# A change to a kernel

A Trainium2 kernel in Tile for eight cores. Each change is traced through the code before it is run; then its result is given, and at the end why.

## The inputs

From the reference program:

~~~python
kernel_name = 'mk_seq_preln_d1_jaxref_r8_c4ad2c'
~~~

The reference program's inputs, by name, type and shape, before any split over the cores:

~~~text
L0_attn_x: bfloat16 [8, 512, 128]
L0_attn_Wq: bfloat16 [128, 16, 64]
L0_attn_bq: bfloat16 [16, 64]
L0_attn_Wk: bfloat16 [128, 16, 64]
L0_attn_bk: bfloat16 [16, 64]
L0_attn_Wv: bfloat16 [128, 16, 64]
L0_attn_bv: bfloat16 [16, 64]
L0_attn_Wo: bfloat16 [16, 64, 128]
L0_attn_bo: bfloat16 [128]
L0_attn_gamma: bfloat16 [128]
L0_attn_beta: bfloat16 [128]
L0_ffn_router_w: bfloat16 [64, 128]
L0_ffn_e_bias: bfloat16 [64]
L0_ffn_Wg: bfloat16 [64, 128, 64]
L0_ffn_Wu: bfloat16 [64, 128, 64]
L0_ffn_Wd: bfloat16 [64, 64, 128]
L0_ffn_SWg: bfloat16 [128, 128]
L0_ffn_SWu: bfloat16 [128, 128]
L0_ffn_SWd: bfloat16 [128, 128]
~~~

## The kernel

This version passes the check below. Lines that stand in the diff are not repeated here, as marked.

~~~python
import concourse.bass as bass
import concourse.tile as tile
from concourse import mybir
# ... lines 4 to 12 stand in the diff
    nc = tc.nc
    out = outs[0]
# ... lines 15 to 298 stand in the diff
~~~

## The check

Each version is built for the chip and then run in the instruction-level simulator with its race detector on. The run must end, and the outputs must be finite and agree with the reference within bounds. A version can fail by a data race, a semaphore race, a deadlock, NaN or inf, wrong values, a read of memory that it has not written, or a refusal by the build. The simulator fills memory that was never written with NaN and refuses most reads of bytes that still belong to an earlier tile. Tile gives a tile its slot at its first write; tiles of one tag take their slots in the order in which the code first writes them, while other ready work may be reordered; a deadlock over slots is found when the kernel is built.

## Change 1, to the kernel above

~~~diff
--- before.py
+++ after.py
@@ -4,9 +4,11 @@
 BF = mybir.dt.bfloat16
 F32 = mybir.dt.float32
 FH = mybir.dt.float16
+I32 = mybir.dt.int32
 ALU = mybir.AluOpType
 AF = mybir.ActivationFunctionType
 AX = mybir.AxisListType
+ET = mybir.EngineType
 def input_shard_spec():
     return {"L0_attn_x": (("core_a", "core_b", "hbm"), None, None)}
 def kernel(tc, ins, outs):
@@ -15,284 +17,411 @@
     I = {k[3:]: v for k, v in ins.items()}
     with tc.tile_pool(name="const", bufs=1) as const, tc.tile_pool(name="work", bufs=1) as work, \
             tc.tile_pool(name="rot", bufs=2) as rot:
-        xt = const.tile([128, 4, 128], BF, name="xt")
-        nc.sync.dma_start(out=xt[:], in_=I["attn_x"].rearrange("b (p t) d -> p (b t) d", t=4))
-        wq = const.tile([128, 1024], BF, name="wq")
-        nc.scalar.dma_start(out=wq[:], in_=I["attn_Wq"].rearrange("d h k -> d (h k)"))
-        wk = const.tile([128, 1024], BF, name="wk")
-        nc.sync.dma_start(out=wk[:], in_=I["attn_Wk"].rearrange("d h k -> d (h k)"))
-        bstk = const.tile([24, 128], BF, name="bstk")
-        for n, nm in enumerate(("attn_bq", "attn_bk", "attn_bv")):
-            nc.scalar.dma_start(out=bstk[8 * n:8 * n + 8, :], in_=I[nm].rearrange("(c h) k -> c (h k)", h=2))
-        wv = const.tile([128, 1024], BF, name="wv")
-        nc.sync.dma_start(out=wv[:], in_=I["attn_Wv"].rearrange("d h k -> d (h k)"))
-        wo = const.tile([128, 8, 128], BF, name="wo")
-        nc.sync.dma_start(out=wo[:], in_=I["attn_Wo"].rearrange("(c h) k d -> (h k) c d", h=2))
-        rwn = const.tile([64, 128], BF, name="rwn")
-        nc.sync.dma_start(out=rwn[:], in_=I["ffn_router_w"][:, :])
-        bc = {}
-        for nm, n in (("attn_bo", 128), ("attn_gamma", 128), ("attn_beta", 128), ("ffn_e_bias", 64)):
-            t = const.tile([128, n], BF, name="bc_" + nm)
-            nc.sync.dma_start(out=t[:], in_=I[nm][:].partition_broadcast(128))
-            bc[nm] = t
-        sg = const.tile([128, 128], BF, name="sg")
-        nc.sync.dma_start(out=sg[:], in_=I["ffn_SWg"][:, :])
-        su = const.tile([128, 128], BF, name="su")
-        nc.sync.dma_start(out=su[:], in_=I["ffn_SWu"][:, :])
-        sd = const.tile([128, 128], BF, name="sd")
-        nc.sync.dma_start(out=sd[:], in_=I["ffn_SWd"][:, :])
-        wg = const.tile([128, 64, 64], BF, name="wg")
-        wu = const.tile([128, 64, 64], BF, name="wu")
-        wd = const.tile([128, 32, 128], BF, name="wd")
-        for q in range(4):
-            e = slice(16 * q, 16 * q + 16)
-            nc.sync.dma_start(out=wg[:, e, :], in_=I["ffn_Wg"][e].rearrange("e h i -> h e i"))
-            nc.sync.dma_start(out=wu[:, e, :], in_=I["ffn_Wu"][e].rearrange("e h i -> h e i"))
-            nc.sync.dma_start(out=wd[:, 8 * q:8 * q + 8, :], in_=I["ffn_Wd"][e].rearrange("(c e) i h -> (e i) c h", e=2))
-        ident = const.tile([128, 128], BF, name="ident")
-        nc.gpsimd.memset(ident[:], 0.0)
-        nc.gpsimd.affine_select(out=ident[:], in_=ident[:], compare_op=ALU.not_equal, fill=1.0, base=0,
-                                pattern=[[-1, 128]], channel_multiplier=1)
-        identh = const.tile([128, 128], FH, name="identh")
-        nc.gpsimd.tensor_copy(out=identh[:], in_=ident[:])
-        identf = const.tile([128, 128], F32, name="identf")
-        nc.gpsimd.tensor_copy(out=identf[:], in_=ident[:])
-        epst = const.tile([128, 2], F32, name="epst")
-        nc.vector.memset(epst[:, 0:1], 1e-5)
-        nc.vector.memset(epst[:, 1:2], 1e-3)
-        V = const.tile([128, 4, 16, 65], FH, name="V")
-        nc.gpsimd.memset(V[:, :, :, 64:65], 1.0)
-        def layernorm_stats(src, eps, nm):
-            st = work.tile([128, 4, 6], F32, name="st_" + nm)
-            mv = work.tile([128, 4, 2], F32, name="mv_" + nm)
-            rs = work.tile([128, 4], F32, name="rs_" + nm)
-            for t in range(4):
-                nc.vector.bn_stats(out=st[:, t, :], in_=src[:, t, :])
-            for t in range(4):
-                nc.vector.bn_aggr(out=mv[:, t, :], in_=st[:, t, :])
-            nc.scalar.activation(out=rs[:], in_=mv[:, :, 1], func=AF.Sqrt, bias=epst[:, 0:1] if eps == 1e-5 else epst[:, 1:2])
-            nc.vector.reciprocal(out=rs[:], in_=rs[:])
-            return mv, rs
-        mv, rs = layernorm_stats(xt, 1e-5, "x")
-        h = const.tile([128, 4, 128], FH, name="h")
-        for t in range(4):
-            nc.vector.tensor_scalar(out=h[:, t, :], in0=xt[:, t, :], scalar1=mv[:, t, 0:1], scalar2=rs[:, t:t + 1],
-                                    op0=ALU.subtract, op1=ALU.mult)
-        hb = const.tile([128, 4, 128], F32, name="hb")
-        for t in range(4):
-            nc.gpsimd.tensor_scalar(out=hb[:, t, :], in0=xt[:, t, :], scalar1=mv[:, t, 0:1], scalar2=rs[:, t:t + 1],
-                                    op0=ALU.subtract, op1=ALU.mult)
-        nc.gpsimd.tensor_tensor(out=hb[:], in0=hb[:], in1=bc["attn_bo"][:].unsqueeze(1).to_broadcast([128, 4, 128]), op=ALU.add)
-        xb = const.tile([128, 4, 128], F32, name="xb")
-        nc.gpsimd.tensor_tensor(out=xb[:], in0=xt[:], in1=bc["attn_beta"][:].unsqueeze(1).to_broadcast([128, 4, 128]), op=ALU.add)
-        hT = const.tile([128, 512], FH, name="hT")
-        bT = const.tile([128, 24], F32, name="bT")
-        rwT = const.tile([128, 64], BF, name="rwT")
-        ctx = const.tile([128, 4, 16, 64], FH, name="ctx")
-        ctxT = const.tile([128, 8, 512], FH, name="ctxT")
-        rden = const.tile([128, 16, 4], F32, name="rden")
-        with tc.psum_pool(name="ps_s", bufs=3) as ps_s, tc.psum_pool(name="ps_o", bufs=2) as ps_o:
-            p = ps_o.tile([128, 512], FH, tag="o")
-            for t in range(4):
-                nc.tensor.transpose(p[:, 128 * t:128 * t + 128], h[:, t, :], identh[:])
-            nc.vector.tensor_copy(out=hT[:], in_=p[:])
-            p = ps_o.tile([128, 512], BF, tag="o")
-            nc.tensor.transpose(p[:, 0:24], bstk[:], ident[0:24, 0:24])
-            nc.vector.tensor_copy(out=bT[:], in_=p[:, 0:24])
-            nc.tensor.transpose(p[:, 64:128], rwn[:], ident[0:64, 0:64])
-            nc.vector.tensor_copy(out=rwT[:], in_=p[:, 64:128])
-            def qk(j):
-                ps = ps_s.tile([128, 2, 512], F32, tag="s")
-                Q = rot.tile([128, 512], FH, tag="Q")
-                K = rot.tile([128, 512], FH, tag="K")
-                nc.tensor.matmul(ps[:, 0, :], lhsT=wq[:, 128 * j:128 * j + 128], rhs=hT[:], start=True, stop=True)
-                nc.tensor.matmul(ps[:, 1, :], lhsT=wk[:, 128 * j:128 * j + 128], rhs=hT[:], start=True, stop=True)
-                nc.vector.tensor_scalar(out=Q[:], in0=ps[:, 0, :], scalar1=bT[:, j:j + 1], scalar2=None, op0=ALU.add)
-                if j == 0:
-                    nc.scalar.activation(out=K[:], in_=ps[:, 1, :], func=AF.Identity, bias=bT[:, 8 + j:9 + j])
-                else:
-                    nc.vector.tensor_scalar(out=K[:], in0=ps[:, 1, :], scalar1=bT[:, 8 + j:9 + j], scalar2=None, op0=ALU.add)
-                return Q, K
-            def scores(j, Q, K):
-                P = rot.tile([128, 4, 2, 512], BF, tag="P")
+        fin = const.tile([128, 4, 128], BF, name="fin")
+        with tc.manual_schedule(engines={ET.PE, ET.Activation, ET.DVE, ET.Pool}):
+            body(tc, nc, I, const, work, rot, fin)
+        every = const.tile([128, 8, 512], BF, name="every")
+        with tc.collective(replica_groups=[list(range(8))], shared_outs=[every[:]], sems=1) as cc:
+            (recv,) = cc.sems
+            inc = cc.remote_dma_broadcast_einops(every[:], fin[:].rearrange("p t d -> p (t d)"), remote_sem=recv,
+                                                 repeat="R p f -> S p R f")
+            cc.wait_inc(recv, inc, acquire=[every[:]])
+        nc.sync.dma_start(out=out.rearrange("r (p t) d -> p r (t d)", t=4), in_=every[:])
+def body(tc, nc, I, const, work, rot, fin):
+    V_, S_, P_, T_ = nc.vector, nc.scalar, nc.gpsimd, nc.tensor
+    def load(name, shape, src, eng=nc.sync):
+        t = const.tile(shape, BF, name=name)
+        eng.dma_start(out=t[:], in_=src)
+        return t
+    xt = load("xt", [128, 4, 128], I["attn_x"].rearrange("b (p t) d -> p (b t) d", t=4))
+    wk = load("wk", [128, 1024], I["attn_Wk"].rearrange("d h k -> d (h k)"))
+    wq = load("wq", [128, 1024], I["attn_Wq"].rearrange("d h k -> d (h k)"))
+    bstk = const.tile([24, 128], BF, name="bstk")
+    for n, nm in enumerate(("attn_bq", "attn_bk", "attn_bv")):
+        nc.sync.dma_start(out=bstk[8 * n:8 * n + 8, :], in_=I[nm].rearrange("(c h) k -> c (h k)", h=2))
+    wv = load("wv", [128, 1024], I["attn_Wv"].rearrange("d h k -> d (h k)"))
+    bc = {}
+    for nm, n in (("attn_bo", 128), ("attn_beta", 128), ("attn_gamma", 128), ("ffn_e_bias", 64)):
+        bc[nm] = load("bc_" + nm, [128, n], I[nm][:].partition_broadcast(128))
+    wo = load("wo", [128, 8, 128], I["attn_Wo"].rearrange("(c h) k d -> (h k) c d", h=2))
+    rwn = load("rwn", [64, 128], I["ffn_router_w"][:, :])
+    sg = load("sg", [128, 128], I["ffn_SWg"][:, :])
+    su = load("su", [128, 128], I["ffn_SWu"][:, :])
+    sd = load("sd", [128, 128], I["ffn_SWd"][:, :])
+    wg = const.tile([128, 64, 64], BF, name="wg")
+    wu = const.tile([128, 64, 64], BF, name="wu")
+    wd = const.tile([128, 32, 128], BF, name="wd")
+    for q in range(4):
+        e = slice(16 * q, 16 * q + 16)
+        nc.sync.dma_start(out=wg[:, e, :], in_=I["ffn_Wg"][e].rearrange("e h i -> h e i"))
+        nc.sync.dma_start(out=wu[:, e, :], in_=I["ffn_Wu"][e].rearrange("e h i -> h e i"))
+        nc.sync.dma_start(out=wd[:, 8 * q:8 * q + 8, :], in_=I["ffn_Wd"][e].rearrange("(c e) i h -> (e i) c h", e=2))
+    epst = const.tile([128, 2], F32, name="epst")
+    V_.memset(epst[:, 0:1], 1e-5)
+    V_.memset(epst[:, 1:2], 1e-3)
+    zero = const.tile([128, 512], BF, name="zero")
+    V_.memset(zero[:], 0.0)
+    pre = const.tile([128, 2], F32, name="pre")
+    S_.activation(out=pre[:], in_=epst[:], func=AF.Ln)
+    S_.activation(out=pre[:], in_=pre[:], func=AF.Exp)
+    ident = const.tile([128, 128], BF, name="ident")
+    P_.memset(ident[:], 0.0)
+    P_.affine_select(out=ident[:], in_=ident[:], compare_op=ALU.not_equal, fill=1.0, base=0,
+                     pattern=[[-1, 128]], channel_multiplier=1)
+    identh = const.tile([128, 128], FH, name="identh")
+    P_.tensor_copy(out=identh[:], in_=ident[:])
+    V = [[const.tile([128, 8, 65], FH, name=f"V{s}{n}") for n in range(2)] for s in range(4)]
+    for s in range(4):
+        for n in range(2):
+            P_.memset(V[s][n][:, :, 64:65], 1.0)
+    identf = const.tile([128, 128], F32, name="identf")
+    P_.tensor_copy(out=identf[:], in_=ident[:])
+    def stats(src, nt, nm):
+        st = work.tile([128, nt, 6], F32, name="st_" + nm)
+        mv = work.tile([128, nt, 2], F32, name="mv_" + nm)
+        for t in range(nt):
+            V_.bn_stats(out=st[:, t, :], in_=src[:, t, :])
+        for t in range(nt):
+            V_.bn_aggr(out=mv[:, t, :], in_=st[:, t, :])
+        return mv
+    def rsqrt_act(mv, nt, ei, nm):
+        rs = work.tile([128, nt], F32, name="rs_" + nm)
+        S_.activation(out=rs[:], in_=mv[:, :, 1], func=AF.Ln, bias=epst[:, ei:ei + 1])
+        S_.activation(out=rs[:], in_=rs[:], func=AF.Exp, scale=-0.5)
+        return rs
+    def rsqrt_newton(mv, nt, eps, nm):
+        v = work.tile([128, nt], F32, name="nv_" + nm)
+        a = work.tile([128, nt], F32, name="na_" + nm)
+        rs = work.tile([128, nt], F32, name="rs_" + nm)
+        V_.tensor_scalar(out=v[:], in0=mv[:, :, 1], scalar1=eps, scalar2=None, op0=ALU.add)
+        V_.tensor_scalar(out=a[:].bitcast(I32), in0=v[:].bitcast(I32), scalar1=1, scalar2=None, op0=ALU.logical_shift_right)
+        V_.tensor_scalar(out=rs[:].bitcast(I32), in0=a[:].bitcast(I32), scalar1=-1, scalar2=0x5f3759df, op0=ALU.mult, op1=ALU.add)
+        for _ in range(3):
+            V_.scalar_tensor_tensor(out=a[:], in0=rs[:], scalar=-0.5, in1=rs[:], op0=ALU.mult, op1=ALU.mult)
+            V_.tensor_tensor(out=a[:], in0=a[:], in1=v[:], op=ALU.mult)
+            V_.scalar_tensor_tensor(out=rs[:], in0=a[:], scalar=1.5, in1=rs[:], op0=ALU.add, op1=ALU.mult)
+        return rs
+    ps_x_cm = tc.psum_pool(name="ps_x", bufs=1)
+    ps_x = ps_x_cm.__enter__()
+    ps_a_cm = tc.psum_pool(name="ps_a", bufs=2)
+    ps_a = ps_a_cm.__enter__()
+    warm = ps_a.tile([128, 2, 512], F32, tag="s")
+    for _ in range(11):
+        T_.matmul(warm[:, 0, :], lhsT=zero[:, 0:128], rhs=zero[:], start=True, stop=True)
+    mv0 = stats(xt, 4, "x")
+    rs0 = rsqrt_act(mv0, 4, 0, "x")
+    h = const.tile([128, 4, 128], FH, name="h")
+    hT = const.tile([128, 512], FH, name="hT")
+    ph = ps_x.tile([128, 512], FH, tag="t")
+    for t in range(4):
+        V_.tensor_scalar(out=h[:, t, :], in0=xt[:, t, :], scalar1=mv0[:, t, 0:1], scalar2=rs0[:, t:t + 1],
+                         op0=ALU.subtract, op1=ALU.mult)
+        T_.transpose(ph[:, 128 * t:128 * t + 128], h[:, t, :], identh[:])
+    bT = const.tile([128, 24], F32, name="bT")
+    V_.tensor_copy(out=hT[:, 0:256], in_=ph[:, 0:256])
+    V_.tensor_copy(out=hT[:, 256:512], in_=ph[:, 256:512])
+    pb = ps_x.tile([128, 512], BF, tag="o")
+    T_.transpose(pb[:, 0:24], bstk[:], ident[0:24, 0:24])
+    V_.tensor_copy(out=bT[:], in_=pb[:, 0:24])
+    rwT = const.tile([128, 64], BF, name="rwT")
+    hb = const.tile([128, 4, 128], F32, name="hb")
+    for t in range(4):
+        P_.tensor_scalar(out=hb[:, t, :], in0=xt[:, t, :], scalar1=mv0[:, t, 0:1], scalar2=rs0[:, t:t + 1],
+                         op0=ALU.subtract, op1=ALU.mult)
+    P_.tensor_tensor(out=hb[:], in0=hb[:], in1=bc["attn_bo"][:].unsqueeze(1).to_broadcast([128, 4, 128]), op=ALU.add)
+    xb = const.tile([128, 4, 128], F32, name="xb")
+    P_.tensor_tensor(out=xb[:], in0=xt[:], in1=bc["attn_beta"][:].unsqueeze(1).to_broadcast([128, 4, 128]), op=ALU.add)
+    K = [const.tile([128, 512], FH, name=f"K{j}") for j in range(8)]
+    Q = {}
+    P = {}
+    ctx = {}
+    ctxT = [[const.tile([128, 256], FH, name=f"ctxT{u}{j}") for j in range(8)] for u in range(2)]
+    rden = const.tile([128, 16, 4], F32, name="rden")
+    sc = {}
+    def kproj(j, on_act=False):
+        ps = ps_a.tile([128, 512], F32, tag="p", name="pk")
+        T_.matmul(ps[:], lhsT=wk[:, 128 * j:128 * j + 128], rhs=hT[:], start=True, stop=True)
+        if on_act:
+            S_.activation(out=K[j][:], in_=ps[:], func=AF.Identity, bias=bT[:, 8 + j:9 + j])
+        else:
+            V_.tensor_scalar(out=K[j][:], in0=ps[:], scalar1=bT[:, 8 + j:9 + j], scalar2=None, op0=ALU.add)
+    def qproj(u, j):
+        ps = ps_a.tile([128, 512], F32, tag="p", name="pq")
+        T_.matmul(ps[:, 0:256], lhsT=wq[:, 128 * j:128 * j + 128], rhs=hT[:, 256 * u:256 * u + 256], start=True, stop=True)
+        q = rot.tile([128, 256], FH, tag="Q", bufs=4, name="Q")
+        V_.tensor_scalar(out=q[:], in0=ps[:, 0:256], scalar1=bT[:, j:j + 1], scalar2=None, op0=ALU.add)
+        Q[u, j] = q
+    def vproj(s, n, on_act=False):
+        ps = ps_a.tile([128, 512], F32, tag="p", name="pv")
+        T_.matmul(ps[:], lhsT=hT[:, 128 * s:128 * s + 128], rhs=wv[:, 512 * n:512 * n + 512], start=True, stop=True)
+        o, i = V[s][n][:, :, 0:64], ps[:].rearrange("p (h k) -> p h k", k=64)
+        if on_act:
+            S_.copy(out=o, in_=i)
+        else:
+            V_.tensor_copy(out=o, in_=i)
+    def scores(m):
+        u, j, sp = m // 16, (m % 16) // 2, m % 2
+        ps = ps_a.tile([128, 2, 512], F32, tag="s", name="sc")
+        for s in range(2):
+            for a in range(2):
+                T_.matmul(ps[:, a, 256 * s:256 * s + 256],
+                          lhsT=K[j][64 * a:64 * a + 64, 128 * (2 * sp + s):128 * (2 * sp + s) + 128],
+                          rhs=Q[u, j][64 * a:64 * a + 64, :], start=True, stop=True)
+        sc[m] = ps
+    def expo(m):
+        p = rot.tile([128, 2, 2, 256], BF, tag="P", bufs=7, name="P")
+        S_.activation(out=p[:].rearrange("p a s q -> p a (s q)"), in_=sc.pop(m)[:], func=AF.Exp, scale=0.125)
+        P[m] = p
+    def pv(u, j):
+        po = ps_x.tile([128, 2, 2, 65], F32, tag="o", name="po")
+        for a in range(2):
+            for qt in range(2):
                 for s in range(4):
-                    ps = ps_s.tile([128, 2, 512], F32, tag="s")
-                    for a in range(2):
-                        nc.tensor.matmul(ps[:, a, :], lhsT=K[64 * a:64 * a + 64, 128 * s:128 * s + 128],
-                                         rhs=Q[64 * a:64 * a + 64, :], start=True, stop=True)
-                    nc.scalar.activation(out=P[:, s, :, :], in_=ps[:], func=AF.Exp, scale=0.125)
-                return P
-            def vproj(s):
-                ps = ps_s.tile([128, 2, 512], F32, tag="s")
-                for n in range(2):
-                    nc.tensor.matmul(ps[:, n, :], lhsT=hT[:, 128 * s:128 * s + 128], rhs=wv[:, 512 * n:512 * n + 512],
-                                     start=True, stop=True)
-                    nc.vector.tensor_copy(out=V[:, s, 8 * n:8 * n + 8, 0:64],
-                                          in_=ps[:, n, :].rearrange("p (h k) -> p h k", k=64))
-            def pv(j, P):
-                for a in range(2):
-                    hh = 2 * j + a
-                    po = ps_o.tile([128, 4, 65], F32, tag="o")
-                    for qt in range(4):
-                        for s in range(4):
-                            nc.tensor.matmul(po[:, qt, :], lhsT=P[:, s, a, 128 * qt:128 * qt + 128], rhs=V[:, s, hh, :],
-                                             start=(s == 0), stop=(s == 3))
-                    nc.vector.reciprocal(out=rden[:, hh, :], in_=po[:, :, 64])
-                    nc.vector.tensor_tensor(out=ctx[:, :, hh, :], in0=po[:, :, 0:64],
-                                            in1=rden[:, hh, :].unsqueeze(2).to_broadcast([128, 4, 64]), op=ALU.mult)
-                pt = ps_o.tile([128, 512], FH, tag="o")
-                for qt in range(4):
-                    nc.tensor.transpose(pt[:, 128 * qt:128 * qt + 128],
-                                        ctx[:, qt, 2 * j:2 * j + 2, :].rearrange("p h k -> p (h k)"), identh[:])
-                nc.vector.tensor_scalar(out=ctxT[:, j, :], in0=pt[:], scalar1=bT[:, 16 + j:17 + j], scalar2=None, op0=ALU.add)
-            QK = qk(0)
-            P = scores(0, *QK)
-            for s in range(4):
-                vproj(s)
-            QK = qk(1)
-            for j in range(8):
-                if j + 1 < 8:
-                    Pn = scores(j + 1, *QK)
-                if j + 2 < 8:
-                    QK = qk(j + 2)
-                pv(j, P)
-                P = Pn
-        x1 = const.tile([128, 4, 128], F32, name="x1")
-        h2 = const.tile([128, 4, 128], F32, name="h2")
-        h2T = const.tile([128, 512], BF, name="h2T")
-        h2L = const.tile([128, 512], BF, name="h2L")
-        y = work.tile([128, 4, 128], F32, name="y")
-        with tc.psum_pool(name="ps_a", bufs=1) as ps_a:
-            pa = ps_a.tile([128, 4, 128], F32, name="pa")
-            for qt in range(4):
-                for j in range(8):
-                    nc.tensor.matmul(pa[:, qt, :], lhsT=ctxT[:, j, 128 * qt:128 * qt + 128], rhs=wo[:, j, :],
-                                     start=(j == 0), stop=(j == 7))
-            for t in range(4):
-                nc.vector.tensor_tensor(out=y[:, t, :], in0=pa[:, t, :], in1=hb[:, t, :], op=ALU.add)
-            mv, rs = layernorm_stats(y, 1e-3, "y")
-            for t in range(4):
-                nc.vector.scalar_tensor_tensor(out=x1[:, t, :], in0=y[:, t, :], scalar=mv[:, t, 0:1], in1=bc["attn_gamma"][:],
-                                               op0=ALU.subtract, op1=ALU.mult)
-                nc.vector.scalar_tensor_tensor(out=x1[:, t, :], in0=x1[:, t, :], scalar=rs[:, t:t + 1], in1=xb[:, t, :],
-                                               op0=ALU.mult, op1=ALU.add)
-            mv, rs = layernorm_stats(x1, 1e-5, "z")
-            pt = ps_a.tile([128, 512], F32, name="pt")
-            for t in range(4):
-                nc.vector.tensor_scalar(out=h2[:, t, :], in0=x1[:, t, :], scalar1=mv[:, t, 0:1], scalar2=rs[:, t:t + 1],
+                    T_.matmul(po[:, a, qt, :], lhsT=P[16 * u + 2 * j + s // 2][:, a, s % 2, 128 * qt:128 * qt + 128],
+                              rhs=V[s][j // 4][:, (2 * j + a) % 8, :], start=(s == 0), stop=(s == 3))
+        r = rden[:, 8 * u + j, :].rearrange("p (a q) -> p a q", a=2)
+        V_.reciprocal(out=r, in_=po[:, :, :, 64])
+        c = rot.tile([128, 2, 2, 64], FH, tag="ctx", bufs=3, name="ctx")
+        V_.tensor_tensor(out=c[:].rearrange("p t a k -> p a t k"), in0=po[:, :, :, 0:64],
+                         in1=r.unsqueeze(3).to_broadcast([128, 2, 2, 64]), op=ALU.mult)
+        ctx[u, j] = c
+    def trc(u, j):
+        pt = ps_x.tile([128, 256], FH, tag="t", name="pt")
+        for qt in range(2):
+            T_.transpose(pt[:, 128 * qt:128 * qt + 128], ctx[u, j][:, qt, :, :].rearrange("p h k -> p (h k)"), identh[:])
+        V_.tensor_scalar(out=ctxT[u][j][:], in0=pt[:], scalar1=bT[:, 16 + j:17 + j], scalar2=None, op0=ALU.add)
+    pa = {}
+    def womm(u, js):
+        if u not in pa:
+            pa[u] = ps_a.tile([128, 2, 128], F32, tag="p", name="pa")
+        for j in js:
+            for qt in range(2):
+                T_.matmul(pa[u][:, qt, :], lhsT=ctxT[u][j][:, 128 * qt:128 * qt + 128], rhs=wo[:, j, :],
+                          start=(j == 0 and qt == 0), stop=(j == 7), skip_group_check=True)
+    x1 = [const.tile([128, 2, 128], F32, name=f"x1{u}") for u in range(2)]
+    h2T = [const.tile([128, 256], BF, name=f"h2T{u}") for u in range(2)]
+    cb = [const.tile([128, 32, 256], BF, name=f"cb{u}") for u in range(2)]
+    def chain(u):
+        y = work.tile([128, 2, 128], F32, name=f"y{u}")
+        h2 = work.tile([128, 2, 128], F32, name=f"h2{u}")
+        h2L = work.tile([128, 256], BF, name=f"h2L{u}")
+        sig = work.tile([128, 2, 64], F32, name=f"sig{u}")
+        sfc = work.tile([128, 2, 64], F32, name=f"sfc{u}")
+        st = {}
+        TT = V_.tensor_tensor
+        tl = lambda nm, *shape: work.tile([128, *shape], F32, name=f"{nm}{u}")
+        def rsq(mv, ei, nm):
+            return rsqrt_act(mv, 2, ei, nm) if u == 0 else rsqrt_newton(mv, 2, (1e-5, 1e-3)[ei], nm)
+        def c1():
+            TT(out=y[:], in0=pa[u][:], in1=hb[:, 2 * u:2 * u + 2, :], op=ALU.add)
+            st["mv"] = stats(y, 2, f"y{u}")
+        def c2():
+            st["rs"] = rsq(st["mv"], 1, f"y{u}")
+            for t in range(2):
+                V_.scalar_tensor_tensor(out=x1[u][:, t, :], in0=y[:, t, :], scalar=st["mv"][:, t, 0:1], in1=bc["attn_gamma"][:],
                                         op0=ALU.subtract, op1=ALU.mult)
-                nc.tensor.transpose(pt[:, 128 * t:128 * t + 128], h2[:, t, :], identf[:])
-            nc.scalar.copy(out=h2T[:], in_=pt[:])
-            nc.vector.tensor_tensor(out=h2L[:], in0=pt[:], in1=h2T[:], op=ALU.subtract)
-        with tc.psum_pool(name="ps_m", bufs=2) as ps_m, tc.psum_pool(name="ps_acc", bufs=1) as ps_acc:
-            acc = ps_acc.tile([128, 4, 128], F32, name="acc")
-            sig = work.tile([128, 4, 64], F32, name="sig")
-            sfc = work.tile([128, 4, 64], F32, name="sfc")
-            pl = ps_acc.tile([128, 4, 64], F32, name="pl")
-            for t in range(4):
-                nc.tensor.matmul(pl[:, t, :], lhsT=h2T[:, 128 * t:128 * t + 128], rhs=rwT[:], start=True, stop=False)
-                nc.tensor.matmul(pl[:, t, :], lhsT=h2L[:, 128 * t:128 * t + 128], rhs=rwT[:], start=False, stop=True)
-            nc.scalar.activation(out=sig[:], in_=pl[:], func=AF.Tanh, scale=0.5)
-            nc.vector.tensor_scalar(out=sig[:], in0=sig[:], scalar1=0.5, scalar2=0.5, op0=ALU.mult, op1=ALU.add)
-            nc.vector.tensor_tensor(out=sfc[:], in0=sig[:], in1=bc["ffn_e_bias"][:].unsqueeze(1).to_broadcast([128, 4, 64]), op=ALU.add)
-            S = sfc[:].rearrange("p t (g e) -> p (t g) e", e=8)
-            TT = nc.vector.tensor_tensor
-            hi1 = work.tile([128, 32, 4], F32, name="hi1")
-            lo1 = work.tile([128, 32, 4], F32, name="lo1")
-            hi2 = work.tile([128, 32, 2], F32, name="hi2")
-            m2 = work.tile([128, 32, 2], F32, name="m2")
-            l2 = work.tile([128, 32, 2], F32, name="l2")
-            hi3 = work.tile([128, 32], F32, name="hi3")
-            m3 = work.tile([128, 32], F32, name="m3")
-            l3 = work.tile([128, 32], F32, name="l3")
+        def c3():
+            for t in range(2):
+                V_.scalar_tensor_tensor(out=x1[u][:, t, :], in0=x1[u][:, t, :], scalar=st["rs"][:, t:t + 1],
+                                        in1=xb[:, 2 * u + t, :], op0=ALU.mult, op1=ALU.add)
+            st["mv2"] = stats(x1[u], 2, f"z{u}")
+        def c4():
+            st["rs2"] = rsq(st["mv2"], 0, f"z{u}")
+        def c5():
+            st["pt"] = ps_x.tile([128, 256], F32, tag="t", name="pt2")
+            for t in range(2):
+                V_.tensor_scalar(out=h2[:, t, :], in0=x1[u][:, t, :], scalar1=st["mv2"][:, t, 0:1], scalar2=st["rs2"][:, t:t + 1],
+                                 op0=ALU.subtract, op1=ALU.mult)
+                T_.transpose(st["pt"][:, 128 * t:128 * t + 128], h2[:, t, :], identf[:])
+        def c6():
+            V_.tensor_copy(out=h2T[u][:], in_=st["pt"][:])
+            TT(out=h2L[:], in0=st["pt"][:], in1=h2T[u][:], op=ALU.subtract)
+        def c7():
+            pl = ps_x.tile([128, 2, 64], F32, tag="t", name="pl")
+            for t in range(2):
+                T_.matmul(pl[:, t, :], lhsT=h2T[u][:, 128 * t:128 * t + 128], rhs=rwT[:], start=True, stop=False)
+                T_.matmul(pl[:, t, :], lhsT=h2L[:, 128 * t:128 * t + 128], rhs=rwT[:], start=False, stop=True)
+            if u == 0:
+                S_.activation(out=sig[:], in_=pl[:], func=AF.Exp, scale=-1.0)
+            else:
+                S_.activation(out=sig[:], in_=pl[:], func=AF.Tanh, scale=0.5)
+        def c8():
+            if u == 0:
+                V_.tensor_scalar(out=sig[:], in0=sig[:], scalar1=1.0, scalar2=None, op0=ALU.add)
+                V_.reciprocal(out=sig[:], in_=sig[:])
+            else:
+                V_.tensor_scalar(out=sig[:], in0=sig[:], scalar1=0.5, scalar2=0.5, op0=ALU.mult, op1=ALU.add)
+            TT(out=sfc[:], in0=sig[:], in1=bc["ffn_e_bias"][:].unsqueeze(1).to_broadcast([128, 2, 64]), op=ALU.add)
+        S = sfc[:].rearrange("p t (g e) -> p (t g) e", e=8)
+        hi1, lo1, hi2, m2, l2 = tl("hi1", 16, 4), tl("lo1", 16, 4), tl("hi2", 16, 2), tl("m2", 16, 2), tl("l2", 16, 2)
+        hi3, m3, l3 = tl("hi3", 16), tl("m3", 16), tl("l3", 16)
+        gs, m8, gr, gm = tl("gs", 2, 12), tl("m8", 2, 8), tl("gr", 2, 12), tl("gm", 2, 8)
+        msk, rep, m8b, cu, cs = tl("msk", 2, 64), tl("rep", 2, 64), tl("m8b", 2, 8), tl("cu", 2, 64), tl("cs", 2)
+        P_.memset(gs[:, :, 8:12], -1e30)
+        def c9():
             TT(out=hi1[:], in0=S[:, :, 0:4], in1=S[:, :, 4:8], op=ALU.max)
             TT(out=lo1[:], in0=S[:, :, 0:4], in1=S[:, :, 4:8], op=ALU.min)
             TT(out=hi2[:], in0=hi1[:, :, 0:2], in1=hi1[:, :, 2:4], op=ALU.max)
             TT(out=m2[:], in0=hi1[:, :, 0:2], in1=hi1[:, :, 2:4], op=ALU.min)
             TT(out=l2[:], in0=lo1[:, :, 0:2], in1=lo1[:, :, 2:4], op=ALU.max)
+        def c10():
             TT(out=l2[:], in0=l2[:], in1=m2[:], op=ALU.max)
             TT(out=hi3[:], in0=hi2[:, :, 0], in1=hi2[:, :, 1], op=ALU.max)
             TT(out=m3[:], in0=hi2[:, :, 0], in1=hi2[:, :, 1], op=ALU.min)
             TT(out=l3[:], in0=l2[:, :, 0], in1=l2[:, :, 1], op=ALU.max)
             TT(out=l3[:], in0=l3[:], in1=m3[:], op=ALU.max)
-            gs = work.tile([128, 4, 12], F32, name="gs")
-            nc.gpsimd.memset(gs[:, :, 8:12], -1e30)
-            m8 = work.tile([128, 4, 8], F32, name="m8")
-            gr = work.tile([128, 4, 12], F32, name="gr")
-            gm = work.tile([128, 4, 8], F32, name="gm")
             TT(out=gs[:, :, 0:8], in0=hi3[:].rearrange("p (t g) -> p t g", g=8), in1=l3[:].rearrange("p (t g) -> p t g", g=8), op=ALU.add)
-            for t in range(4):
-                nc.vector.max(out=m8[:, t, :], in_=gs[:, t, 0:8])
-            nc.vector.memset(m8[:, :, 4:8], -1e30)
-            for t in range(4):
-                nc.vector.match_replace(out=gr[:, t, :], in_to_replace=m8[:, t, :], in_values=gs[:, t, :], imm_value=1e30)
-            nc.vector.tensor_scalar(out=gm[:], in0=gr[:, :, 0:8], scalar1=1e30, scalar2=None, op0=ALU.is_equal)
-            msk = work.tile([128, 4, 64], F32, name="msk")
+        def c11():
+            for t in range(2):
+                V_.max(out=m8[:, t, :], in_=gs[:, t, 0:8])
+            V_.memset(m8[:, :, 4:8], -1e30)
+            for t in range(2):
+                V_.match_replace(out=gr[:, t, :], in_to_replace=m8[:, t, :], in_values=gs[:, t, :], imm_value=1e30)
+            V_.tensor_scalar(out=gm[:], in0=gr[:, :, 0:8], scalar1=1e30, scalar2=None, op0=ALU.is_equal)
             TT(out=msk[:].rearrange("p t (g e) -> p (t g) e", e=8), in0=S,
-               in1=gm[:].rearrange("p t g -> p (t g)").unsqueeze(2).to_broadcast([128, 32, 8]), op=ALU.mult)
-            rep = work.tile([128, 4, 64], F32, name="rep")
-            m8b = work.tile([128, 4, 8], F32, name="m8b")
-            for t in range(4):
-                nc.vector.max(out=m8b[:, t, :], in_=msk[:, t, :])
-            for t in range(4):
-                nc.vector.match_replace(out=rep[:, t, :], in_to_replace=m8b[:, t, :], in_values=msk[:, t, :], imm_value=-1e30)
-            cu = work.tile([128, 4, 64], F32, name="cu")
-            nc.vector.scalar_tensor_tensor(out=cu[:], in0=rep[:], scalar=-1e30, in1=sig[:], op0=ALU.is_equal, op1=ALU.mult)
-            cs = work.tile([128, 4], F32, name="cs")
-            nc.vector.reduce_sum(out=cs[:], in_=cu[:], axis=AX.X)
-            nc.vector.tensor_scalar(out=cs[:], in0=cs[:], scalar1=1e-20, scalar2=0.4, op0=ALU.add, op1=ALU.mult)
-            nc.vector.reciprocal(out=cs[:], in_=cs[:])
-            coef = work.tile([128, 4, 64], BF, name="coef")
-            TT(out=coef[:], in0=cu[:], in1=cs[:].unsqueeze(2).to_broadcast([128, 4, 64]), op=ALU.mult)
-            pc = ps_acc.tile([64, 512], BF, name="pc")
-            for t in range(4):
-                nc.tensor.transpose(pc[:, 128 * t:128 * t + 128], coef[:, t, :], ident[:])
-            cT = work.tile([64, 512], BF, name="cT")
-            nc.vector.tensor_copy(out=cT[:], in_=pc[:])
-            dco = nc.dram_tensor("dco", [64, 512], BF)
+               in1=gm[:].rearrange("p t g -> p (t g)").unsqueeze(2).to_broadcast([128, 16, 8]), op=ALU.mult)
+        def c12():
+            for t in range(2):
+                V_.max(out=m8b[:, t, :], in_=msk[:, t, :])
+            for t in range(2):
+                V_.match_replace(out=rep[:, t, :], in_to_replace=m8b[:, t, :], in_values=msk[:, t, :], imm_value=-1e30)
+            V_.scalar_tensor_tensor(out=cu[:], in0=rep[:], scalar=-1e30, in1=sig[:], op0=ALU.is_equal, op1=ALU.mult)
+            V_.reduce_sum(out=cs[:], in_=cu[:], axis=AX.X)
+        def c13():
+            V_.tensor_scalar(out=cs[:], in0=cs[:], scalar1=1e-20, scalar2=0.4, op0=ALU.add, op1=ALU.mult)
+            V_.reciprocal(out=cs[:], in_=cs[:])
+            coef = work.tile([128, 2, 64], BF, name=f"coef{u}")
+            TT(out=coef[:], in0=cu[:], in1=cs[:].unsqueeze(2).to_broadcast([128, 2, 64]), op=ALU.mult)
+            st["pc"] = ps_x.tile([64, 256], BF, tag="t", name="pc")
+            for t in range(2):
+                T_.transpose(st["pc"][:, 128 * t:128 * t + 128], coef[:, t, :], ident[:])
+        def c14():
+            cT = work.tile([64, 256], BF, name=f"cT{u}")
+            V_.tensor_copy(out=cT[:], in_=st["pc"][:])
+            dco = nc.dram_tensor(f"dco{u}", [64, 256], BF)
             nc.sync.dma_start(out=dco[:, :], in_=cT[:])
-            cb = const.tile([128, 32, 512], BF, name="cb")
             dv = dco[:, :].rearrange("(c a) t -> a c t", a=2)
-            for q in range(4):
+            for q in range(2):
                 for a in range(2):
-                    nc.sync.dma_start(out=cb[64 * a:64 * a + 64, 8 * q:8 * q + 8, :],
-                                      in_=dv[a, 8 * q:8 * q + 8, :].partition_broadcast(64))
-            first = [True]
-            def expert(gw, uw, dw, cbv, eng, last):
-                pg = ps_m.tile([128, 512], F32, tag="g")
-                pu = ps_m.tile([128, 512], F32, tag="u")
-                nc.tensor.matmul(pg[:], lhsT=gw, rhs=h2T[:], start=True, stop=True)
-                nc.tensor.matmul(pu[:], lhsT=uw, rhs=h2T[:], start=True, stop=True)
-                ga = rot.tile([128, 512], BF, tag="ga", bufs=3)
-                nc.scalar.activation(out=ga[:], in_=pg[:], func=AF.Silu)
-                hu = rot.tile([128, 512], BF, tag="hu", bufs=34)
-                nc.vector.tensor_tensor(out=hu[:], in0=ga[:], in1=pu[:], op=ALU.mult)
-                def down():
-                    hm = hu
-                    if cbv is not None:
-                        hm = rot.tile([128, 512], BF, tag="hm", bufs=4)
-                        eng.tensor_tensor(out=hm[:], in0=hu[:], in1=cbv, op=ALU.mult)
-                    for t in range(4):
-                        nc.tensor.matmul(acc[:, t, :], lhsT=hm[:, 128 * t:128 * t + 128], rhs=dw, start=first[0], stop=last,
-                                         skip_group_check=True)
-                        first[0] = False
-                return down
-            downs = [expert(sg[:], su[:], sd[:], None, None, False)]
-            LAG = 12
-            for c in range(32):
-                downs.append(expert(wg[:, 2 * c:2 * c + 2, :].rearrange("p e i -> p (e i)"),
-                                    wu[:, 2 * c:2 * c + 2, :].rearrange("p e i -> p (e i)"), wd[:, c, :], cb[:, c, :],
-                                    nc.gpsimd if c % 3 == 2 else nc.vector, c == 31))
-                if len(downs) > LAG:
-                    downs.pop(0)()
-            while downs:
-                downs.pop(0)()
-            fin = const.tile([128, 512], BF, name="fin")
-            nc.vector.tensor_tensor(out=fin[:], in0=acc[:].rearrange("p t d -> p (t d)"),
-                                    in1=x1[:].rearrange("p t d -> p (t d)"), op=ALU.add)
-        every = const.tile([128, 8, 512], BF, name="every")
-        with tc.collective(replica_groups=[list(range(8))], shared_outs=[every[:]], sems=1) as cc:
-            (recv,) = cc.sems
-            inc = cc.remote_dma_broadcast_einops(every[:], fin[:], remote_sem=recv, repeat="R p f -> S p R f")
-            cc.wait_inc(recv, inc, acquire=[every[:]])
-        nc.sync.dma_start(out=out.rearrange("r (p t) d -> p r (t d)", t=4), in_=every[:])
+                    nc.sync.dma_start(out=cb[u][64 * a:64 * a + 64, 16 * q:16 * q + 16, :],
+                                      in_=dv[a, 16 * q:16 * q + 16, :].partition_broadcast(64))
+        return [c1, c2, c3, c4, c5, c6, c7, c8, c9, c10, c11, c12, c13, c14]
+    def rwt():
+        pr = ps_x.tile([128, 64], BF, tag="t", name="prw")
+        T_.transpose(pr[:], rwn[:], ident[0:64, 0:64])
+        V_.tensor_copy(out=rwT[:], in_=pr[:])
+    kproj(0, on_act=True)
+    qproj(0, 0)
+    scores(0)
+    kproj(1)
+    qproj(0, 1)
+    extra = {m: [] for m in range(34)}
+    for m, (s, n) in {0: (0, 0), 1: (1, 0), 5: (0, 1), 6: (1, 1), 7: (2, 1), 8: (3, 1)}.items():
+        extra[m].append(lambda s=s, n=n: vproj(s, n))
+    extra[0].append(lambda: vproj(2, 0))
+    extra[1].append(lambda: vproj(3, 0, on_act=True))
+    extra[12].append(rwt)
+    extra[19].append(lambda: womm(0, range(8)))
+    ch0 = chain(0)
+    for n, m in enumerate((20, 21, 22, 22, 23, 24, 25, 26, 27, 28, 29, 30, 31, 31)):
+        extra[m].append(ch0[n])
+    def jm(m, lag):
+        m -= lag
+        return (m // 16, (m % 16) // 2) if 0 <= m < 32 and m % 2 == 0 else None
+    for m in range(32):
+        if m + 1 < 32:
+            scores(m + 1)
+        expo(m)
+        x = jm(m, -4)
+        if x:
+            if x[0] == 0:
+                kproj(x[1])
+            qproj(*x)
+        x = jm(m, 2)
+        if x:
+            pv(*x)
+        x = jm(m, 3)
+        if x:
+            trc(*x)
+            if x[0] == 1 and x[1] >= 1:
+                womm(1, [0, 1] if x[1] == 1 else [x[1]])
+        for f in extra[m]:
+            f()
+    ch1 = chain(1)
+    ps_a_box = {}
+    def moe_unit(u, c, act_copy, eng, last):
+        pm = ps_a_box["p"]
+        sh = c < 0
+        n = 1 if sh else 2
+        pg = pm.tile([128, 512], F32, tag="g", bufs=3, name="pg")
+        pu = pm.tile([128, 512], F32, tag="u", bufs=2, name="pu")
+        for i in range(n):
+            cc = 2 * c + i
+            gw = sg[:] if sh else wg[:, 2 * cc:2 * cc + 2, :].rearrange("p e i -> p (e i)")
+            T_.matmul(pg[:, 256 * i:256 * i + 256], lhsT=gw, rhs=h2T[u][:], start=True, stop=True)
+        for i in range(n):
+            cc = 2 * c + i
+            uw = su[:] if sh else wu[:, 2 * cc:2 * cc + 2, :].rearrange("p e i -> p (e i)")
+            T_.matmul(pu[:, 256 * i:256 * i + 256], lhsT=uw, rhs=h2T[u][:], start=True, stop=True)
+        w = 256 * n
+        ga = rot.tile([128, 512], BF, tag="ga", bufs=3, name="ga")
+        S_.activation(out=ga[:, 0:w], in_=pg[:, 0:w], func=AF.Silu)
+        hu = rot.tile([128, 512], BF, tag="hu", bufs=12, name="hu")
+        if act_copy:
+            uc = rot.tile([128, 512], BF, tag="uc", bufs=3, name="uc")
+            S_.copy(out=uc[:, 0:w], in_=pu[:, 0:w])
+            V_.tensor_tensor(out=hu[:, 0:w], in0=ga[:, 0:w], in1=uc[:, 0:w], op=ALU.mult)
+        else:
+            V_.tensor_tensor(out=hu[:, 0:w], in0=ga[:, 0:w], in1=pu[:, 0:w], op=ALU.mult)
+        st = {"hm": hu}
+        def mul():
+            hm = rot.tile([128, 512], BF, tag="hm", bufs=6, name="hm")
+            eng.tensor_tensor(out=hm[:], in0=hu[:], in1=cb[u][:, 2 * c:2 * c + 2, :].rearrange("p c t -> p (c t)"), op=ALU.mult)
+            st["hm"] = hm
+        def down():
+            for i in range(n):
+                dw = sd[:] if sh else wd[:, 2 * c + i, :]
+                for t in range(2):
+                    T_.matmul(acc[:, 2 * u + t, :], lhsT=st["hm"][:, 256 * i + 128 * t:256 * i + 128 * t + 128], rhs=dw,
+                              start=ps_a_box.pop("first", False), stop=last and i == n - 1, skip_group_check=True)
+        return (None if sh else mul), down
+    pv(1, 7)
+    trc(1, 7)
+    womm(1, [7])
+    ch1[0]()
+    ps_a_cm.__exit__(None, None, None)
+    ps_m_cm = tc.psum_pool(name="ps_m", bufs=1)
+    ps_a_box["p"] = ps_m_cm.__enter__()
+    acc = ps_a_box["p"].tile([128, 4, 128], F32, name="acc")
+    ps_a_box["first"] = True
+    muls, downs = [], []
+    def drain(nm, nd):
+        while len(muls) > nm:
+            f = muls.pop(0)
+            if f:
+                f()
+        while len(downs) > nd:
+            downs.pop(0)()
+    def finish(u):
+        V_.tensor_tensor(out=fin[:, 2 * u:2 * u + 2, :], in0=acc[:, 2 * u:2 * u + 2, :], in1=x1[u][:], op=ALU.add)
+    chq = ch1[1:]
+    for c in range(-1, 16):
+        f = moe_unit(0, c, True, V_ if c % 4 == 3 else P_, c == 15)
+        muls.append(f[0])
+        downs.append(f[1])
+        drain(1, 4)
+        if chq:
+            chq.pop(0)()
+    while chq:
+        chq.pop(0)()
+    for c in range(-1, 16):
+        f = moe_unit(1, c, c % 2 == 0, V_ if c % 2 or c >= 13 else P_, c == 15)
+        muls.append(f[0])
+        downs.append(f[1])
+        drain(3 if c < 12 else 1, 7 if c < 8 else 4)
+        if c == 6:
+            finish(0)
+    drain(0, 0)
+    finish(1)
+    ps_m_cm.__exit__(None, None, None)
+    ps_x_cm.__exit__(None, None, None)
~~~

### Trace

1. Hunks in order.
 - The header adds `I32` and `ET`.
 - `kernel` allocates `fin` early, runs `body` under `tc.manual_schedule` for PE, Activation, DVE and Pool, and the broadcast now reads flattened `fin`.
 - Loads all go to `nc.sync`. New tiles include `zero`, `pre`, eight `V` tiles, eight `K`, sixteen `ctxT`, and halves of `x1`, `h2T` and `cb`.
 - Stats split into `rsqrt_act` (Ln then Exp) and `rsqrt_newton` (integer bits).
 - PSUM: `ps_x` (bufs 1, tags `t`, `o`), `ps_a` (bufs 2, tags `s`, `p`), then `ps_m` (`g` 3, `u` 2, `acc`).
 - Attention runs as 32 half-steps, the router as `c1`..`c14` per half, and the experts as units with `muls` and `downs` queues.

2. PSUM space. `ps_x` takes 2 banks. In `ps_a`, `s` is [128,2,512] F32, 2 banks × 2 = 4, and `p` is 1 × 2 = 2. That makes 8. After `ps_a_cm.__exit__`, `ps_m` takes 3+2+1 = 6, again 8 with `ps_x`. The pools close last-in first-out. `po` is 2·2·65·4 = 1040 bytes, inside one bank.

3. SBUF. The `const` tiles come to about 115 KiB (`cb` 32, weights about 33, `K`, `ctxT`, `V` and `every` about 8 each). `rot` is about 42 KiB (`P` 14, `hu` 12, `hm` 6) and `work` roughly 15 KiB. The sum is far below 208 KiB.

4. Does fixed order deadlock on `p`? `pa[1]` is first written at m=21, from `trc(1,1)` through `womm(1, [0, 1])`, and lives until `ch1[0]()`. Meanwhile `qproj` runs at m=22, 24 and 26 for (1,5), (1,6), (1,7). Each of those tiles is written and read at once, so the other slot cycles if slots come from whatever is free, which is how Tile allocates. `pa[0]` is written in `extra[19]`; at m=20 `qproj(1,4)` takes the other slot and `c1` in `extra[20]` frees `pa[0]` before m=21. Two slots are enough.

5. Tag `t` has one slot. `trc` runs at odd m. `c5` writes `pt2` at m=23 after that trip's `trc`; `c6` reads it at m=24, an even trip. `c7` writes and reads `pl` at m=25 after `trc`. `c13` and `c14` both sit in `extra[31]`, after `trc(1,6)`. `rwt` at m=12 completes within itself. For `ch1`, `c5`/`c6` and `c13`/`c14` are consecutive and nothing else uses `t` between them. No tile is held past a later claim.

6. Attention indices.
 - First trips: `scores(0)` uses `K[0]`, `Q[0,0]`; m=0 issues `scores(1)`, `expo(0)`, then `kproj(2)`, `qproj(0,2)`. m=10 makes `K[7]`; from m=12 only `qproj(1,·)` runs.
 - `Q` with 4 slots holds three at most.
 - `pv(0,0)` at m=2 needs `V[0..3][0]`: written in `extra[0]` (s=0, 2) and `extra[1]` (s=1, 3). `pv(0,4)` at m=10 needs `V[s][1]`, written at 5 to 8. Column 64 is set by the Pool memset in every tile.
 - `pv(1,6)` is at m=30; `pv(1,7)` follows the loop. `P[16 * u + 2 * j + s // 2]` with `s % 2` matches `scores`, where `sp = m % 2` and the key block is `2 * sp + s`.
 - At most four of seven `P` slots are live.

7. Could row tiles collide? `scores` uses partitions 64a, which are different row tiles. The output is `ps[:, a, ...]`, so a=0 and a=1 land in separate banks. The two s halves share a bank from the same row tile, and the second `start=True` clears bits, not data; s=0 needs no further accumulation.

8. Is `pa` accumulated correctly with `start=(j == 0 and qt == 0)`? The Trainium skill's PSUM page says the first matmul's flag clears the whole bank on the written quadrants, and a later unflagged matmul overwrites where bits are clear. So qt=1 at j=0 overwrites and j=1..7 add. j=0 always comes first: `range(8)` for half 0, `[0, 1]` for half 1. `trc(0,7)` at m=17 precedes `womm` at 19. Closed by that bank rule.

9. `acc` uses the same idea: `ps_a_box.pop("first", False)` yields True once, for the shared unit's t=0. All four column blocks have clear bits, so the first write to each overwrites. `finish(0)` runs at c=6 of pass two: after `drain(3, 7)` the seven remaining downs are c=0..6 of u=1, so every u=0 down was issued. DVE reads `acc` beside later PE writes to that bank; Tile serializes same-bank pairs across engines. The reverse order, an earlier down against that read, is the same tracked dependency.

10. `hm` has 6 slots and order is fixed; can a `mul` wait on a `down` behind it? Pass one: before a drain muls 2, downs 5; one mul leaves at most 4 `hm`. Pass two starts with 3 live (c=12, 13, 14). At c=1 the mul of 0:15 makes 4. At c=2 the popped mul is `None`, and down 12 leaves 3. Steady: downs 8, muls 3 after the pop, so 5 live, then one down. At c=12 three muls on one live make 4. The bound 6 holds. `hu`: pending muls plus a shared tile, well below 12; `ga`, `uc`, `pg`, `pu` are consumed inside the unit.

11. Router. `sig` for u=0 is 1/(1+exp(-x)), for u=1 the tanh form; both give the sigmoid. `gs[:, :, 8:12]` is set by Pool inside `chain` before `c11`. `rwT` exists from m=12. `tl` names with suffix u do not collide (`hi10`, `hi11`, `hi20`). `dco{u}` is written by one DMA and read by four through the Tile-tracked tensor; q=0, 1 and a=0, 1 cover all 32 chunks and 128 partitions of `cb[u]`.

12. `rsqrt_newton`: the shift is a bit operation, exact. The `mult -1, add 0x5f3759df` goes through fp32, as the Trainium skill's Vector engine page says integers are exact only below 2^24. Values near 1.6e9 round by at most a few hundred units, about 1e-5 relative on a seed already 3% off. Three steps `rs*(1.5-0.5*v*rs*rs)` erase it. The result stays inside int32. Whether the builder takes the integer immediate 1 on a bitcast operand is not shown; the form is an ordinary one.

13. Operand rules. Pool ops touch SBUF only (`hm`, `hb`, `xb`, memsets). DVE ops have at most one PSUM input (`pu`, `po`, `pa`, `acc`, `pt2`). Transposes match dtypes: `ph`/`h` FH, `pc`/`coef` BF, `pt2`/`h2` F32. `warm` reads `zero`, written by the DVE memset; nothing reads `warm`.

14. Weighing. No definite fault appears. The riskiest access is `finish(0)` reading `acc` amid accumulation, closed by `drain(3 if c < 12 else 1, 7 if c < 8 else 4)` leaving only u=1 downs. The remaining risks are slot waits under fixed order and the integer seed. The version is expected to pass.

Verdict before the run: it passes the check (chance of passing: 80 in 100).

### Result

The version passed the check.

## Why change 1 passed

A near version deadlocked:

~~~text
concourse.bass_interp.DeadlockException: Deadlock detected!
Tile pq_782 (needed by I-783, InstMatmult from kernel.py::150) is waiting for a slot of tag 'p' of pool 'ps_a' (bufs=2); all of that tag's slots are held by pa_755, pa_758.
If the tiles on a line above must be live at the same time, raise bufs= for their tag or give some of them another tag.
Core 0, ins I-785, InstTensorScalarPtr from kernel.py::152 deadlocked waiting for instruction I-783, InstMatmult from kernel.py::150 to complete in instruction I-785
Core 0, ins I-787, InstMatmult from kernel.py::180 deadlocked waiting for instruction I-783, InstMatmult from kernel.py::150 to start in instruction I-787
[cut]
~~~

From that version to this one:

~~~diff
--- before.py
+++ after.py
@@ -344,6 +344,6 @@
         if x:
             trc(*x)
-            if x[0] == 1:
-                womm(1, [x[1]])
+            if x[0] == 1 and x[1] >= 1:
+                womm(1, [0, 1] if x[1] == 1 else [x[1]])
         for f in extra[m]:
             f()
~~~

The place that decides is tag `p` of `ps_a`, which has two slots. `pa[0]` is first written by `extra[19].append(lambda: womm(0, range(8)))` and is released only after `c1`, which `extra[20]` runs at the end of trip 20. In that same trip `qproj(1, 4)` comes earlier and also needs a `p` slot.

The line that keeps one free is `if x[0] == 1 and x[1] >= 1:` with `[0, 1] if x[1] == 1`. It moves the first write of `pa[1]` from `trc(1, 0)` at m=19 to `trc(1, 1)` at m=21, after `c1` has been issued.

The near version called `womm(1, [0])` at m=19, so `pa[1]` and then `pa[0]` filled both slots. Its message says so: `pq_782` waits for tag `p`, "held by pa_755, pa_758". I-783 is the matmul in `qproj`, I-785 its `tensor_scalar`, and I-787 likely the `pv(1, 1)` matmul queued behind it on PE. `c1`'s read of `pa[0]`, the first read that would free a slot, comes later in the DVE order than I-785.

The deciding rule comes from the message, together with the code's order: a tile waits until a slot of its tag is released.

The trace in hindsight. Step 4 decided it: it names `pa[1]` at m=21, `qproj(1,4)` at m=20 and `c1` freeing `pa[0]` before m=21, which is what separates this version from the near one. Recounted, `trc(1, 1)` falls at 18+3=21 and `qproj(1, 4)` at 24-4=20, as stated. The `hm` count of step 10 also holds: the peak is 5 of 6. Step 14 ranked `finish(0)` as the riskiest access; the near run points to step 4's slots instead. Step 12 left open whether the builder takes the integer immediates on bitcast operands; the pass settles that, and that the values stay within bounds in the simulator. It settles nothing about the chip.

To carry over. When a change keeps an accumulator in a PSUM tag shared with short-lived tiles under a fixed schedule, list for each trip which slots are held when the next tile of that tag is first written, and check that the read which releases a slot is issued before that write.
